# A change to a kernel

A Trainium2 kernel in Tile for eight cores. Each change is traced through the code before it is run; then its result is given, and at the end why.

## The inputs

From the reference program:

~~~python
kernel_name = 'mk_adj_resnorm_d2_adj_256_fabafa'
def setup_float32(seed: int = 0):
    np.random.seed(seed)
    _w = jnp.asarray
    def _rec_inputs():
        import jax
        import jax.numpy as jnp
        _gk = jax.random.key(0)
        x = -0.0002928 + 1 * jax.random.normal(jax.random.fold_in(_gk, 1), (16, 1024, 256), jnp.float32)
        _a = jax.random.bernoulli(jax.random.fold_in(_gk, 2), 0.03125, (1024, 1024))
        _a = jnp.logical_or(_a, jnp.swapaxes(_a, -1, -2))
        _a = jnp.logical_or(_a, jnp.eye(1024, dtype=bool))
        _af = _a.astype(jnp.float32)
        _af = _af * jax.random.uniform(jax.random.fold_in(_gk, 3), (1024, 1024), jnp.float32, 0.05, 5.06092)
        adj = _af
        return x, adj
    x, adj = _rec_inputs()
    def _L0_gnn_setup():
        import jax, jax.numpy as jnp
        import numpy as np
        HEADS = 4
        key = jax.random.key(0)
        k1, k2, k3 = jax.random.split(key, 3)
        B, N, C = (16, 1024, 256)
        x = jax.random.normal(k1, (B, N, C), dtype=jnp.float32)
        para = jnp.ones((1, C, 32, 32), dtype=jnp.float32)
        adj = jax.random.normal(k2, (N, N), dtype=jnp.float32)
        kv_w = jax.random.normal(k3, (C, 2 * C), dtype=jnp.float32) * 0.02
        return {'x': x, 'para': para, 'adj': adj, 'kv_w': kv_w}
    _L0_gnn_all = _L0_gnn_setup()
    _L0_gnn_in = {k: v for k, v in _L0_gnn_all.items() if k in ('para', 'kv_w', )}
    del _L0_gnn_all
    def _L1_gnn_setup():
        import jax, jax.numpy as jnp
        import numpy as np
        EPS = 1e-05
        def _batchnorm(x, gamma, beta):
            mu = jnp.mean(x, axis=0)
            var = jnp.var(x, axis=0)
            return (x - mu) * jax.lax.rsqrt(var + EPS) * gamma + beta
        key = jax.random.key(0)
        ks = jax.random.split(key, 4)
        b, n, d, h, o = (32, 2048, 256, 512, 256)
        features = jax.random.normal(ks[0], (b, n, d), dtype=jnp.float32)
        A = jax.random.uniform(ks[1], (n, n), dtype=jnp.float32)
        lim1 = float(np.sqrt(6.0 / (d + h)))
        W1 = jax.random.uniform(ks[2], (h, d), minval=-lim1, maxval=lim1, dtype=jnp.float32)
        b1 = jnp.zeros((h,), jnp.float32)
        lim2 = float(np.sqrt(6.0 / (h + o)))
        W2 = jax.random.uniform(ks[3], (o, h), minval=-lim2, maxval=lim2, dtype=jnp.float32)
        b2 = jnp.zeros((o,), jnp.float32)
        g1 = jnp.ones((h,), jnp.float32)
        be1 = jnp.zeros((h,), jnp.float32)
        g2 = jnp.ones((o,), jnp.float32)
        be2 = jnp.zeros((o,), jnp.float32)
        return {'features': features, 'A': A, 'W1': W1, 'b1': b1, 'g1': g1, 'be1': be1, 'W2': W2, 'b2': b2, 'g2': g2, 'be2': be2}
    _L1_gnn_all = _L1_gnn_setup()
    _L1_gnn_in = {k: v for k, v in _L1_gnn_all.items() if k in ('W1', 'b1', 'g1', 'be1', 'W2', 'b2', 'g2', 'be2', )}
    del _L1_gnn_all
    return {
        "x": x,
        "adj": adj,
        "L0_gnn_para": _L0_gnn_in["para"],
        "L0_gnn_kv_w": _L0_gnn_in["kv_w"],
        "L1_gnn_W1": _L1_gnn_in["W1"],
        "L1_gnn_b1": _L1_gnn_in["b1"],
        "L1_gnn_g1": _L1_gnn_in["g1"],
        "L1_gnn_be1": _L1_gnn_in["be1"],
        "L1_gnn_W2": _L1_gnn_in["W2"],
        "L1_gnn_b2": _L1_gnn_in["b2"],
        "L1_gnn_g2": _L1_gnn_in["g2"],
        "L1_gnn_be2": _L1_gnn_in["be2"],
    }
def setup_inputs():
    return {k: jnp.asarray(v).astype(jnp.bfloat16) for k, v in setup_float32(0).items()}
~~~

## The kernel

This version passes the check below. Parts that the changes do not touch are left out, as marked.

~~~python
from contextlib import ExitStack
import numpy as np
from concourse import dve_ops, mybir
from concourse.kernels.custom_comms.operand import DstId, remote_transfer
from concourse.libnrt import (
    TRN2_NUM_CORES_PER_NODE,
    PhysicalAddress,
    get_dma_mask_from_physical,
    logical_to_physical_core_id,
)
from concourse.masks import make_identity
NODE = TRN2_NUM_CORES_PER_NODE
BF = mybir.dt.bfloat16
F32 = mybir.dt.float32
ACT = mybir.ActivationFunctionType
ALU = mybir.AluOpType
AX = mybir.AxisListType
B = 2
N = 1024
C = 256
T = 8
H = 4
HD = 64
HID = 512
EPS = 1e-5
FMAX = 3.4028234e38
SM_SCALE = 1.0 * (1.0 + 1e-6) / (np.sqrt(HD) + 1e-6)
PIECES = (2, 2, 4, 4, 4)
WARM1 = 12
BUDGET = 520
FILL = 700
def input_shard_spec():
    return {"x": (("core_a", "core_b", "hbm"), None, None)}
def kernel(tc, ins, outs):
    nc = tc.nc
    out = outs[0]
    x_d, adj_d = ins["x"], ins["adj"]
    ET = mybir.EngineType
    with tc.sbuf_pool(name="keep", bufs=1) as keep, ExitStack() as pstack, ExitStack() as astack:
        psx = astack.enter_context(tc.psum_pool(name="psx", bufs=2))
        pso = astack.enter_context(tc.psum_pool(name="pso", bufs=2))
        psm = astack.enter_context(tc.psum_pool(name="psm", bufs=2))
        def misc(shape=(128, 512)):
            return psm.tile(list(shape), F32, name="misc")
        def xtile():
            return psx.tile([128, 2, 512], F32, name="X")
        def otile(shape=(128, 512)):
            return pso.tile(list(shape), F32, name="O")
        ident = keep.tile([128, 128], BF, name="ident")
        make_identity(nc, ident[:])
        eps_t = keep.tile([128, 1], F32, name="eps_t")
        nc.vector.memset(eps_t[:], EPS)
        x1 = keep.tile([128, B, T, C], BF, name="x1")
        W1T = keep.tile([128, 2, HID], BF, name="W1T")
        W2T = keep.tile([128, 4, C], BF, name="W2T")
        g1 = keep.tile([128, 4], BF, name="g1")
        be1 = keep.tile([128, 4], BF, name="be1")
        g2 = keep.tile([128, 2], BF, name="g2")
        be2 = keep.tile([128, 2], BF, name="be2")
        hraw = keep.tile([128, 4, B, N], BF, name="hraw")
        st1 = keep.tile([128, 4, 2 * B, 6], F32, name="st1")
        with tc.sbuf_pool(name="early", bufs=1) as ep, tc.sbuf_pool(name="work", bufs=2) as wp:
            xs = ep.tile([128, B, T, C], BF, name="xs")
            xT = ep.tile([128, B, 2, N], BF, name="xT")
            adj = ep.tile([128, T, N], BF, name="adj")
            AT = ep.tile([128, T, N], BF, name="AT")
            para = ep.tile([128, 2, N], BF, name="para")
            kvw = ep.tile([128, 2, 2 * C], BF, name="kvw")
            kT = ep.tile([128, B, 2, N], BF, name="kT")
            qT = ep.tile([128, B, 2, N], BF, name="qT")
            va = ep.tile([128, B, T, H, HD + 1], BF, name="va")
            att = ep.tile([128, B, T, C], BF, name="att")
            fs = ep.tile([128, B, T, C], BF, name="fs")
            aggT = ep.tile([128, B, 2, N], BF, name="aggT")
            drow = ep.tile([128, N], F32, name="drow")
            rec = ep.tile([128, B, 4, 2, 2, 2], F32, name="rec")
# ... lines 77 to 97 left out
            invc = ep.tile([128, 128], BF, name="invc")
            nc.vector.memset(invc[:], 1.0 / C)
            onec = ep.tile([128, 1], BF, name="onec")
            nc.vector.memset(onec[:], 1.0)
            warm = fs[:, 0, 0:2, :].rearrange("p t c -> p (t c)")
            nc.gpsimd.memset(warm, 0.0)
            mhalf = ep.tile([128, T], F32, name="mhalf")
            nc.vector.memset(mhalf[:], -0.5)
            ones_f = ep.tile([128, 128], F32, name="ones_f")
            nc.gpsimd.memset(ones_f[:], 1.0)
            nc.gpsimd.memset(va[:, :, :, :, HD : HD + 1], 1.0)
            cn = ep.tile([128, B, T], F32, name="cn")
            ncn = ep.tile([128, B, T], F32, name="ncn")
            nc1 = ep.tile([128, T], F32, name="nc1")
            crow, chalf, W = {}, {}, {}
            def mm(out_ap, lhsT, rhs, start, stop):
                nc.tensor.matmul(out_ap, lhsT=lhsT, rhs=rhs, start=start, stop=stop)
            def rowmean(ps_ap, b, hf):
                for k in range(2):
                    mm(ps_ap, invc[:], xT[:, b, k, hf * 512 : (hf + 1) * 512], k == 0, k == 1)
            def colmean(pc, b, neg):
                for t in range(T):
                    for k in range(2):
                        mm(
                            pc[:, t : t + 1], xT[:, b, k, t * 128 : (t + 1) * 128], invc[:, 0:1],
                            t == 0 and k == 0, t == T - 1 and k == 1,
                        )
                nc.vector.tensor_copy(cn[:, b, :], pc[:, 0:T])
                nc.vector.tensor_scalar(out=ncn[:, b, :], in0=pc[:, 0:T], scalar1=neg, scalar2=None, op0=ALU.mult)
            def q_evac(b, ct, n0, n1, ps_ap):
                nc.vector.custom_op(
                    dve_ops.TENSOR_MUL_SAT, out=qT[:, b, ct, n0:n1], in0=ps_ap, in1=para[:, ct, n0:n1], s0=FMAX, s1=0.0
                )
            def kT_mm(ps_ap, b, hp, n0, n1):
                for k in range(2):
                    mm(ps_ap, kvw[:, k, hp * 128 : (hp + 1) * 128], xT[:, b, k, n0:n1], k == 0, k == 1)
            def v_piece(b, t2):
                ps = misc((128, 2, C))
                for i in range(2):
                    for k in range(2):
                        mm(
                            ps[:, i, :], xT[:, b, k, (2 * t2 + i) * 128 : (2 * t2 + i + 1) * 128],
                            kvw[:, k, C : 2 * C], i == 0 and k == 0, i == 1 and k == 1,
                        )
                evac(va[:, b, 2 * t2 : 2 * t2 + 2, :, 0:HD], ps[:].rearrange("p t (h d) -> p t h d", h=H))
                yield 526
            def kT_piece(b, hp, hf):
                ps = misc()
                kT_mm(ps[:], b, hp, hf * 512, hf * 512 + 512)
                evac(kT[:, b, hp, hf * 512 : hf * 512 + 512], ps[:])
                yield 526
            def u0_abs(t):
                u = wp.tile([128, N], F32, name="u", bufs=3)
                nc.scalar.activation(out=u[:], in_=crow0, func=ACT.Abs, bias=ncn[:, 0, t : t + 1])
                return u, -1.0, 0.0
            def u0_min(t):
                u = wp.tile([128, N], F32, name="u", bufs=3)
                nc.vector.scalar_tensor_tensor(
                    out=u[:], in0=crow0, scalar=cn[:, 0, t : t + 1], in1=chalf[0], op0=ALU.min, op1=ALU.subtract
                )
                return u, 2.0, ncn[:, 0, t : t + 1]
            def w0_sig(u, sc, bias):
                sg = wp.tile([128, N], BF, name="sg", bufs=3)
                nc.scalar.activation(out=sg[:], in_=u[:], func=ACT.Sigmoid, scale=sc, bias=bias)
                return sg
            def w0_mult(t, sg, eng):
                W[0, t] = wp.tile([128, N], BF, name="W", bufs=9)
                eng.tensor_tensor(out=W[0, t][:], in0=sg[:], in1=adj[:, t, :], op=ALU.mult)
            U1 = {}
            def u1_tile(t, how):
                if how == "pool":
                    u = wp.tile([128, N], F32, name="up", bufs=1)
                    nc.gpsimd.tensor_scalar(
                        out=u[:], in0=crow[1][:], scalar1=cn[:, 1, t : t + 1], scalar2=2.0, op0=ALU.min, op1=ALU.mult
                    )
                    nc.gpsimd.tensor_tensor(out=u[:], in0=u[:], in1=crow[1][:], op=ALU.subtract)
                    U1[t] = (u, 0.5, ncn[:, 1, t : t + 1])
                elif how == "act":
                    u = wp.tile([128, N], F32, name="u", bufs=3)
                    nc.scalar.activation(out=u[:], in_=crow[1][:], func=ACT.Abs, bias=nc1[:, t : t + 1])
                    U1[t] = (u, -0.5, 0.0)
                else:
                    u = wp.tile([128, N], F32, name="u", bufs=3)
                    nc.vector.scalar_tensor_tensor(
                        out=u[:], in0=crow[1][:], scalar=cn[:, 1, t : t + 1], in1=chalf[1][:],
                        op0=ALU.min, op1=ALU.subtract,
                    )
                    U1[t] = (u, 1.0, ncn[:, 1, t : t + 1])
            deg = ep.tile([128, T], F32, name="deg")
            dinv = ep.tile([128, T], F32, name="dinv")
            nd = fs[:, 1, 0:4, :].rearrange("p t (a c) -> p (t a) c", a=2)
            ddm = aggT[:, 1, :, :].rearrange("p d n -> p (d n)").bitcast(F32).rearrange("p (t c) -> p t c", t=T)
            noti = ep.tile([128, 128], BF, name="noti")
            nc.gpsimd.tensor_scalar(out=noti[:], in0=ident[:], scalar1=-1.0, scalar2=1.0, op0=ALU.mult, op1=ALU.add)
            def diag_blocks():
                for t in range(T):
                    blk = AT[:, t, t * 128 : (t + 1) * 128]
                    nc.gpsimd.tensor_tensor(out=nd[:, t, :], in0=blk, in1=noti[:], op=ALU.mult)
                for t in range(T):
                    blk = AT[:, t, t * 128 : (t + 1) * 128]
                    nc.gpsimd.tensor_tensor(out=blk, in0=blk, in1=ident[:], op=ALU.add)
            def degrees():
                pd = misc()
                for t in range(T):
                    for k in range(T):
                        mm(pd[:, t : t + 1], adj[:, k, t * 128 : (t + 1) * 128], onec[:], t == 0 and k == 0, False)
                    for k in range(T):
                        src = nd[:, t, :] if k == t else AT[:, k, t * 128 : (t + 1) * 128]
                        mm(pd[:, t : t + 1], src, onec[:], False, t == T - 1 and k == T - 1)
                    yield 460
                nc.vector.tensor_scalar(out=deg[:], in0=pd[:, 0:T], scalar1=1.0, scalar2=None, op0=ALU.add)
                nc.gpsimd.tensor_tensor(out=dinv[:], in0=deg[:], in1=mhalf[:], op=ALU.pow)
                for t in range(T):
                    nc.gpsimd.tensor_scalar(
                        out=ddm[:, t, :], in0=ident[:], scalar1=dinv[:, t : t + 1], scalar2=None, op0=ALU.mult
                    )
            def drow_piece(hf):
                pr = misc()
                for i in range(4):
                    mm(pr[:, i * 128 : (i + 1) * 128], ones_f[:], ddm[:, 4 * hf + i, :], i == 0, i == 3)
                    if i % 2:
                        yield 500
                nc.vector.tensor_copy(drow[:, hf * 512 : (hf + 1) * 512], pr[:])
            def g1_piece(ct, hf):
                ps = misc()
                sl = slice(hf * 512, (hf + 1) * 512)
                for t in range(T):
                    mm(ps[:], xs[:, 1, t, ct * 128 : (ct + 1) * 128], W[1, t][:, sl], t == 0, t == T - 1)
                    if t % 2 == 1:
                        yield 526
                q_evac(1, ct, hf * 512, hf * 512 + 512, ps[:])
            def agg_mm(ps_ap, b, dt, nh, m0, m1):
                for mt in range(m0, m1):
                    mm(
                        ps_ap, fs[:, b, mt, dt * 128 : (dt + 1) * 128], AT[:, mt, nh * 512 : (nh + 1) * 512],
                        mt == 0, mt == T - 1,
                    )
            def agg_evac(b, dt, nh, ps_ap):
                sl = slice(nh * 512, (nh + 1) * 512)
                nc.vector.tensor_tensor(out=aggT[:, b, dt, sl], in0=ps_ap, in1=drow[:, sl], op=ALU.mult)
            def agg_piece(b, dt, nh):
                ps = misc()
                for m in range(0, T, 2):
                    agg_mm(ps[:], b, dt, nh, m, m + 2)
                    yield 526
                agg_evac(b, dt, nh, ps[:])
            def h_mm(ps_ap, b, ht, nh):
                for k in range(2):
                    mm(ps_ap, W1T[:, k, ht * 128 : (ht + 1) * 128], aggT[:, b, k, nh * 512 : (nh + 1) * 512], k == 0, k == 1)
            def h_piece(b, ht, nh):
                ps = misc()
                h_mm(ps[:], b, ht, nh)
                sl = slice(nh * 512, (nh + 1) * 512)
                evac(
                    hraw[:, ht, b, sl], ps[:],
                    (620, lambda: nc.vector.bn_stats(st1[:, ht, b * 2 + nh, :], hraw[:, ht, b, sl])),
                )
                yield 526
            def ln1_stats(b, nq):
                ts2 = slice(nq * 2, nq * 2 + 2)
                nc.vector.tensor_tensor(out=att[:, b, ts2, :], in0=att[:, b, ts2, :], in1=xs[:, b, ts2, :], op=ALU.add)
                s6 = wp.tile([128, 2, 6], F32, name="s6")
                mv = wp.tile([128, 2, 2], F32, name="mv")
                for i in range(2):
                    nc.vector.bn_stats(s6[:, i, :], att[:, b, nq * 2 + i, :])
                for i in range(2):
                    nc.vector.bn_aggr(mv[:, i, :], s6[:, i, :])
                return mv
            def ln1_apply(b, nq, dst, mv, sc, eng):
                for i in range(2):
                    t = nq * 2 + i
                    eng.tensor_scalar(
                        out=dst[:, b, t, :], in0=att[:, b, t, :], scalar1=mv[:, i, 0:1], scalar2=sc[:, i : i + 1],
                        op0=ALU.subtract, op1=ALU.mult,
                    )
            def ln1(b, nq):
                cell = {}
                def stats():
                    mv = cell["mv"] = ln1_stats(b, nq)
                    ve = wp.tile([128, 2], F32, name="ve")
                    nc.gpsimd.tensor_scalar(out=ve[:], in0=mv[:, :, 1], scalar1=EPS, scalar2=None, op0=ALU.add)
                    rs = cell["rs"] = wp.tile([128, 2], F32, name="rs")
                    nc.gpsimd.tensor_tensor(out=rs[:], in0=ve[:], in1=mhalf[:, 0:2], op=ALU.pow)
                    rd = cell["rd"] = wp.tile([128, 2], F32, name="rd")
                    nc.gpsimd.tensor_tensor(out=rd[:], in0=rs[:], in1=dinv[:, nq * 2 : nq * 2 + 2], op=ALU.mult)
                def apply():
                    ln1_apply(b, nq, fs, cell["mv"], cell["rd"], nc.vector)
                    ln1_apply(b, nq, x1, cell["mv"], cell["rs"], nc.gpsimd)
                return [(1250, stats), (0, None), (0, None), (520, apply)]
            def ln1_last(b, nq):
                mv = ln1_stats(b, nq)
                rs = wp.tile([128, 2], F32, name="rs")
                nc.scalar.activation(out=rs[:], in_=mv[:, :, 1], func=ACT.Sqrt, bias=eps_t[:, 0:1])
                nc.vector.reciprocal(rs[:], rs[:])
                rd = wp.tile([128, 2], F32, name="rd")
                nc.vector.tensor_tensor(out=rd[:], in0=rs[:], in1=dinv[:, nq * 2 : nq * 2 + 2], op=ALU.mult)
                ln1_apply(b, nq, fs, mv, rd, nc.vector)
                ln1_apply(b, nq, x1, mv, rs, nc.gpsimd)
            groups = [(b, 2 * h2 + i, hp) for b in range(B) for h2 in range(2) for hp in range(2) for i in range(2)]
            units = [g + (mp,) for g in groups for mp in range(4)]
            NU = len(units)
            Xs, Ps, Os = {}, {}, {}
            def S(u):
                b, nq, hp, mp = units[u]
                Xs[u] = xtile()
                for i in range(2):
                    mt = 2 * mp + i
                    for j in range(2):
                        pj = slice(j * 64, (j + 1) * 64)
                        mm(
                            Xs[u][:, j, i * 256 : (i + 1) * 256], kT[pj, b, hp, mt * 128 : (mt + 1) * 128],
                            qT[pj, b, hp, nq * 256 : (nq + 1) * 256], True, True,
                        )
            def EXP(u):
                Ps[u] = wp.tile([128, 2, 512], BF, name="P", bufs=6)
                nc.scalar.activation(
                    out=Ps[u][:], in_=Xs.pop(u)[:], func=ACT.Exp, scale=SM_SCALE * (2.0 if units[u][0] == 0 else 1.0)
                )
            def PV(u):
                b, nq, hp, mp = units[u]
                if mp == 0:
                    Os[0] = otile((128, 2, 2, HD + 1))
                o, P = Os[0], Ps.pop(u)
                for i in range(2):
                    for j in range(2):
                        for nt in range(2):
                            mm(
                                o[:, j, nt, :], P[:, j, i * 256 + nt * 128 : i * 256 + (nt + 1) * 128],
                                va[:, b, 2 * mp + i, 2 * hp + j, :],
                                mp == 0 and i == 0 and j == 0 and nt == 0, mp == 3 and i == 1 and j == 1 and nt == 1,
                            )
                if mp == 3:
                    r = rec[:, b, nq, hp, :, :]
                    nc.vector.reciprocal(r, o[:, :, :, HD])
                    nc.vector.tensor_tensor(
                        out=att[:, b, nq * 2 : nq * 2 + 2, hp * 128 : (hp + 1) * 128].rearrange(
                            "p t (j d) -> p j t d", j=2
                        ),
                        in0=o[:, :, :, 0:HD], in1=r.unsqueeze(3).broadcast_to([128, 2, 2, HD]), op=ALU.mult,
                    )
                    if hp == 1 and (b, nq) != (1, 3):
                        fill.extend(ln1(b, nq))
            ABS0, ORDER0 = (0, 3, 6), (0, 2, 1, 3, 5, 4, 6, 7)
            with tc.manual_schedule(engines={ET.PE, ET.Activation, ET.DVE}):
                nc.scalar.activation(out=nc1[:, 0:1], in_=eps_t[:], func=ACT.Sigmoid)
                wps = otile()
                for i in range(8):
                    mm(wps[:], warm[:, 0:128], warm, i == 0, i == 7)
                cps = otile()
                colmean(cps, 0, -1.0)
                c0, k0 = xtile(), xtile()
                for hf in range(2):
                    rowmean(c0[:, hf, :], 0, hf)
                crow0 = c0[:].rearrange("p h n -> p (h n)")
                for hf in range(2):
                    kT_mm(k0[:, hf, :], 0, 0, hf * 512, hf * 512 + 512)
                ch0 = wp.tile([128, N], F32, name="chalf", bufs=1)
                nc.scalar.activation(out=ch0[:], in_=crow0, func=ACT.Copy, scale=0.5)
                chalf[0] = ch0[:]
                u, sg = {}, {}
                u[0] = u0_abs(0)
                nc.vector.tensor_copy(kT[:, 0, 0, :], k0[:].rearrange("p h n -> p (h n)"))
                u[1] = u0_min(1)
                sg[0] = w0_sig(*u[0])
                sg[1] = w0_sig(*u[1])
                u[2] = u0_min(2)
                w0_mult(0, sg[0], nc.vector)
                w0_mult(1, sg[1], nc.gpsimd)
                sg[2] = w0_sig(*u[2])
                u[3] = u0_abs(3)
                u[4] = u0_min(4)
                w0_mult(2, sg[2], nc.vector)
                sg[3] = w0_sig(*u[3])
                sg[4] = w0_sig(*u[4])
                u[5] = u0_min(5)
                w0_mult(3, sg[3], nc.vector)
                w0_mult(4, sg[4], nc.gpsimd)
                sg[5] = w0_sig(*u[5])
                u[6] = u0_abs(6)
                u[7] = u0_min(7)
                w0_mult(5, sg[5], nc.vector)
                sg[6] = w0_sig(*u[6])
                sg[7] = w0_sig(*u[7])
                w0_mult(6, sg[6], nc.vector)
                w0_mult(7, sg[7], nc.vector)
                ga = xtile()
                gb = [misc() for _ in range(2)]
                acc = [[ga[:, 0, :], ga[:, 1, :]], [gb[0][:], gb[1][:]]]
                for i, t in enumerate(ORDER0):
# ... lines 387 to 398 left out
                def evac(out_ap, ps, then=None):
                    def on_act():
                        nc.scalar.copy(out=out_ap, in_=ps)
                        if then:
                            fill.append(then)
                    if evac_on_act:
                        flush_act()
                        act_jobs.append(on_act)
                    else:
                        nc.vector.tensor_copy(out_ap, ps)
                        if then:
                            fill.append(then)
                def flush_act():
                    for j in act_jobs:
                        j()
                    act_jobs.clear()
                fill, act_jobs = [], []
                bg = []
                def mean1():
                    pc = misc()
                    colmean(pc, 1, -0.5)
                    nc.vector.tensor_scalar(out=nc1[:], in0=cn[:, 1, :], scalar1=-1.0, scalar2=None, op0=ALU.mult)
                    yield 400
                    crow[1] = wp.tile([128, N], F32, name="crow", bufs=1)
                    chalf[1] = wp.tile([128, N], F32, name="chalf", bufs=1)
                    for hf in range(2):
                        pc = misc()
                        sl = slice(hf * 512, hf * 512 + 512)
                        for k in range(2):
                            mm(pc[:], invc[:], xT[:, 1, k, sl], k == 0, k == 1)
                        nc.vector.tensor_copy(crow[1][:, sl], pc[:])
                        yield 526
                    nc.vector.tensor_scalar(out=chalf[1][:], in0=crow[1][:], scalar1=0.5, scalar2=None, op0=ALU.mult)
                for t2 in range(4):
                    bg.append((0, t2, v_piece(0, t2)))
                bg.append((0, 3, mean1()))
                for hf in range(2):
                    bg.append((0, 4, kT_piece(0, 1, hf)))
                bg.append((4, 10, degrees()))
                for hf in range(2):
                    bg.append((0, 28, kT_piece(1, 0, hf)))
                for hf in range(2):
                    bg.append((14, 24, drow_piece(hf)))
                for t2 in range(4):
                    bg.append((10, 30, v_piece(1, t2)))
                for hf in range(2):
                    bg.append((24, 28 + 18 * hf, g1_piece(0, hf)))
                    if hf == 0:
                        for h2 in range(2):
                            bg.append((24, 36, kT_piece(1, 1, h2)))
                    bg.append((24, 36 + 18 * hf, g1_piece(1, hf)))
                for nh in range(2):
                    for dt in range(2):
                        bg.append((38, NU, agg_piece(0, dt, nh)))
                    for ht in range(4):
                        bg.append((38, NU, h_piece(0, ht, nh)))
                budget = 0.0
                def pull(u, add):
                    nonlocal budget
                    budget = min(budget + add, 1000)
                    while bg and (bg[0][1] <= u or (budget > 0 and bg[0][0] <= u)):
                        if bg[0][0] == 24 and len(w1_done) < T:
                            if bg[0][1] > u:
                                break
                            while len(w1_done) < T:
                                f = fill.pop(0)[1]
                                if f:
                                    f()
                        try:
                            budget -= next(bg[0][2])
                        except StopIteration:
                            bg.pop(0)
                fbudget = 0.0
                def refill(add):
                    nonlocal fbudget
                    fbudget = min(fbudget + add, 1300)
                    while fill and fbudget > 0:
                        cost, f = fill.pop(0)
                        if f is None:
                            break
                        f()
                        fbudget -= cost
                def u1_half(t, hf):
                    sl = slice(hf * 512, (hf + 1) * 512)
                    if hf == 0:
                        U1[t] = (wp.tile([128, N], F32, name="u", bufs=3), 1.0, ncn[:, 1, t : t + 1])
                    nc.vector.scalar_tensor_tensor(
                        out=U1[t][0][:, sl], in0=crow[1][:, sl], scalar=cn[:, 1, t : t + 1], in1=chalf[1][:, sl],
                        op0=ALU.min, op1=ALU.subtract,
                    )
                    if hf == 1:
                        u1_done.add(t)
                def tanh1(t):
                    uu, sc, bias = U1[t]
                    TH[t] = wp.tile([128, N], F32, name="th")
                    nc.scalar.activation(out=TH[t][:], in_=uu[:], func=ACT.Tanh, scale=sc, bias=bias)
                    fill[:0] = [(660, lambda hf=hf: w1_half(t, hf)) for hf in range(2)]
                def w1_half(t, hf):
                    sl = slice(hf * 512, (hf + 1) * 512)
                    if hf == 0:
                        W[1, t] = wp.tile([128, N], BF, name="W", bufs=9)
                    nc.vector.scalar_tensor_tensor(
                        out=W[1, t][:, sl], in0=TH[t][:, sl], scalar=1.0, in1=adj[:, t, sl], op0=ALU.add, op1=ALU.mult
                    )
                    if hf == 1:
                        w1_done.add(t)
                TH, w1_done, u1_done = {}, set(), set()
                how1 = ("act", "dve", "pool", "dve", "act", "pool", "dve", "dve")
                diag_blocks()
                for u in range(NU + 1):
                    if u == 4:
                        u1_tile(2, "pool")
                        u1_tile(5, "pool")
                    t = (u - 2) // 2
                    if 2 < u <= 16 and u % 2 == 0 and t < T and how1[t] == "dve":
                        fill[:0] = [(660, lambda t=t, hf=hf: u1_half(t, hf)) for hf in range(2)]
                    if u < NU:
                        EXP(u)
                    t = (u - 6) // 2
                    if 6 <= u <= 20 and u % 2 == 0:
                        if how1[t] == "act":
                            u1_tile(t, "act")
                        while not (how1[t] != "dve" or t in u1_done) or len(TH) - len(w1_done) > 1:
                            f = fill.pop(0)[1]
                            if f:
                                f()
                        tanh1(t)
                    flush_act()
                    if u + 2 < NU:
                        S(u + 2)
                    evac_on_act = u >= 28
                    refill(FILL)
                    pull(u, BUDGET)
                    if u >= 1:
                        PV(u - 1)
                    if u == 0:
                        q_evac(0, 1, 0, 512, acc[1][0])
                while bg or fill or act_jobs:
                    while bg:
                        for _ in bg[0][2]:
                            pass
                        bg.pop(0)
                    for j in act_jobs:
                        j()
                    act_jobs.clear()
                    while fill:
                        f = fill.pop(0)[1]
                        if f:
                            f()
                astack.close()
                ps8 = pstack.enter_context(tc.psum_pool(name="ps8", bufs=8))
                def bank(shape=(128, 512)):
                    return ps8.tile(list(shape), F32, name="bank")
                ag = {(dt, nh): bank() for nh in range(2) for dt in range(2)}
                for mt in range(6):
                    for nh in range(2):
                        for dt in range(2):
                            agg_mm(ag[dt, nh][:], 1, dt, nh, mt, mt + 1)
                ln1_last(1, 3)
                for nh in range(2):
                    for mt in range(6, T):
                        for dt in range(2):
                            agg_mm(ag[dt, nh][:], 1, dt, nh, mt, mt + 1)
                    for dt in range(2):
                        agg_evac(1, dt, nh, ag[dt, nh][:])
                for nh in range(2):
                    for ht in range(4):
                        ps = bank()
                        h_mm(ps[:], 1, ht, nh)
                        nc.vector.bn_stats(st1[:, ht, 2 + nh, :], ps[:])
                        nc.scalar.copy(out=hraw[:, ht, 1, nh * 512 : (nh + 1) * 512], in_=ps[:])
        def keep_warm(n, src):
            ps = bank()
            for i in range(n):
                nc.tensor.matmul(ps[:], lhsT=ident[:], rhs=src, start=i == 0, stop=i == n - 1)
        def exchange(st, nt, name):
            trip = keep.tile([128, nt, 3], F32, name=f"trip{name}")
            mv = keep.tile([128, nt, 2], F32, name=f"mv{name}")
# ... lines 577 to 581 left out
            slots = keep.tile([128, 8, nt, 3], F32, name=f"slots{name}")
# ... lines 583 to 588 left out
            gm = keep.tile([128, nt, 2], F32, name=f"gm{name}")
# ... lines 590 to 592 left out
        def scale_shift(gm, g, be, nt, name):
            sd = keep.tile([128, nt], F32, name=f"sd{name}")
            nc.scalar.activation(out=sd[:], in_=gm[:, :, 1], func=ACT.Sqrt, bias=eps_t[:, 0:1])
            nc.vector.reciprocal(sd[:], sd[:])
            s = keep.tile([128, nt], F32, name=f"s{name}")
            tn = keep.tile([128, nt], F32, name=f"t{name}")
            nc.vector.tensor_tensor(out=s[:], in0=sd[:], in1=g[:], op=ALU.mult)
            nc.vector.tensor_tensor(out=tn[:], in0=gm[:, :, 0], in1=s[:], op=ALU.mult)
            nc.vector.tensor_tensor(out=tn[:], in0=tn[:], in1=be[:], op=ALU.subtract)
            return s, tn
# ... lines 603 to 605 left out
        with tc.sbuf_pool(name="late", bufs=1) as lp, tc.sbuf_pool(name="lw", bufs=4) as lw:
            npc = len(PIECES)
            off = [sum(PIECES[:i]) for i in range(npc)]
            near = [lp.tile([128, 3, PIECES[i], C], BF, name=f"near{i}") for i in range(npc)]
            far = [lp.tile([128, 4, PIECES[i], C], BF, name=f"far{i}") for i in range(npc)]
            hr = lp.tile([128, 4, B, N], BF, name="hr")
            oraw = lp.tile([128, 2, B * N], BF, name="oraw")
            yT = lp.tile([128, 2, B * N], BF, name="yT")
            fin = [lp.tile([128, PIECES[i], C], BF, name=f"fin{i}") for i in range(npc)]
            st2 = lp.tile([128, 2, 4, 6], F32, name="st2")
            hv = hraw[:].rearrange("p h b n -> p h (b n)")
            hrv = hr[:].rearrange("p h b n -> p h (b n)")
            t1 = keep.tile([128, 4], F32, name="t1")
# ... lines 619 to 651 left out
            ) as cc:
                for pc in range(npc):
# ... lines 654 to 659 left out
                    for q in range(PIECES[pc] // 2):
                        ps2 = bank((128, 2, C))
                        s6 = lw.tile([128, 2, 6], F32, name="s6l")
                        mv = lw.tile([128, 2, 2], F32, name="mvl")
# ... lines 664 to 679 left out
                        sd = lw.tile([128, 2], F32, name="sdl")
                        nm = lw.tile([128, 2], F32, name="nml")
# ... lines 682 to 715 left out
            def put(i, ranks):
                for r in ranks:
                    src = fin[i][:] if r == 0 else near[i][:, r - 1, :, :] if r < 4 else far[i][:, r - 4, :, :]
                    nc.sync.dma_start(out=ov[:, r, off[i] : off[i] + PIECES[i], :], in_=src)
# ... lines 720 to 730 left out
def recv_total(arm, ranks):
    lg0 = arm.logical % NODE - arm.logical % 8
    dst = logical_to_physical_core_id(lg0, arm.node_id_4, trn_type="TRN2")
    total = 0
    for r in ranks:
        src = logical_to_physical_core_id(lg0 + r, arm.node_id_4, trn_type="TRN2")
        total += bin(get_dma_mask_from_physical(src, dst)).count("1")
    return total
~~~

## The check

Each version is built for the chip and then run in the instruction-level simulator with its race detector on. The run must end, and the outputs must be finite and agree with the reference within bounds. A version can fail by a data race, a semaphore race, a deadlock, NaN or inf, wrong values, a read of memory that it has not written, or a refusal by the build. The simulator fills memory that was never written with NaN and refuses most reads of bytes that still belong to an earlier tile. Tile gives a tile its slot at its first write; tiles of one tag take their slots in the order in which the code first writes them, while other ready work may be reordered; a deadlock over slots is found when the kernel is built. The race detector takes semaphore waits and drains, with what follows from them, as order. Queue order serves between TensorE's matmuls and transposes, except in the row-tile case below; on another engine it does not order a compute instruction's write after an earlier compute instruction's read, whatever the distance. It also counts as data races, when nothing orders them, two engines on one PSUM bank and 32-partition quadrant, reads included; two matmuls from different row tiles of one tiling mode into one bank and quadrant; and two Pool instructions in which different Q7 cores both read or both write the same 16 partitions, the cores being counted from each operand's start partition. A wait on an engine's compute instruction covers its earlier compute instructions. Most reads of SBUF or PSUM bytes last written under another tensor's name are refused, padding included.

## Change 1, to the kernel above

~~~diff
--- before.py
+++ after.py
@@ -38,14 +38,14 @@
     ET = mybir.EngineType
     with tc.sbuf_pool(name="keep", bufs=1) as keep, ExitStack() as pstack, ExitStack() as astack:
         psx = astack.enter_context(tc.psum_pool(name="psx", bufs=2))
-        pso = astack.enter_context(tc.psum_pool(name="pso", bufs=2))
+        pso = astack.enter_context(tc.psum_pool(name="pso", bufs=1))
         psm = astack.enter_context(tc.psum_pool(name="psm", bufs=2))
         def misc(shape=(128, 512)):
             return psm.tile(list(shape), F32, name="misc")
         def xtile():
             return psx.tile([128, 2, 512], F32, name="X")
-        def otile(shape=(128, 512)):
-            return pso.tile(list(shape), F32, name="O")
+        def otile():
+            return pso.tile([128, 2, 512], F32, name="O")
         ident = keep.tile([128, 128], BF, name="ident")
         make_identity(nc, ident[:])
         eps_t = keep.tile([128, 1], F32, name="eps_t")
@@ -110,6 +110,8 @@
             ncn = ep.tile([128, B, T], F32, name="ncn")
             nc1 = ep.tile([128, T], F32, name="nc1")
             crow, chalf, W = {}, {}, {}
+            def utile(t):
+                return hraw[:, t % 4, :, :].rearrange("p b n -> p (b n)").bitcast(F32)
             def mm(out_ap, lhsT, rhs, start, stop):
                 nc.tensor.matmul(out_ap, lhsT=lhsT, rhs=rhs, start=start, stop=stop)
             def rowmean(ps_ap, b, hf):
@@ -147,42 +149,34 @@
                 evac(kT[:, b, hp, hf * 512 : hf * 512 + 512], ps[:])
                 yield 526
             def u0_abs(t):
-                u = wp.tile([128, N], F32, name="u", bufs=3)
-                nc.scalar.activation(out=u[:], in_=crow0, func=ACT.Abs, bias=ncn[:, 0, t : t + 1])
+                u = utile(t)
+                nc.scalar.activation(out=u, in_=crow0, func=ACT.Abs, bias=ncn[:, 0, t : t + 1])
                 return u, -1.0, 0.0
             def u0_min(t):
-                u = wp.tile([128, N], F32, name="u", bufs=3)
+                u = utile(t)
                 nc.vector.scalar_tensor_tensor(
-                    out=u[:], in0=crow0, scalar=cn[:, 0, t : t + 1], in1=chalf[0], op0=ALU.min, op1=ALU.subtract
+                    out=u, in0=crow0, scalar=cn[:, 0, t : t + 1], in1=chalf[0], op0=ALU.min, op1=ALU.subtract
                 )
                 return u, 2.0, ncn[:, 0, t : t + 1]
             def w0_sig(u, sc, bias):
-                sg = wp.tile([128, N], BF, name="sg", bufs=3)
-                nc.scalar.activation(out=sg[:], in_=u[:], func=ACT.Sigmoid, scale=sc, bias=bias)
+                sg = wp.tile([128, N], BF, name="sg", bufs=4)
+                nc.scalar.activation(out=sg[:], in_=u, func=ACT.Sigmoid, scale=sc, bias=bias)
                 return sg
             def w0_mult(t, sg, eng):
                 W[0, t] = wp.tile([128, N], BF, name="W", bufs=9)
                 eng.tensor_tensor(out=W[0, t][:], in0=sg[:], in1=adj[:, t, :], op=ALU.mult)
             U1 = {}
             def u1_tile(t, how):
+                u = utile(t)
                 if how == "pool":
-                    u = wp.tile([128, N], F32, name="up", bufs=1)
                     nc.gpsimd.tensor_scalar(
-                        out=u[:], in0=crow[1][:], scalar1=cn[:, 1, t : t + 1], scalar2=2.0, op0=ALU.min, op1=ALU.mult
+                        out=u, in0=crow[1][:], scalar1=cn[:, 1, t : t + 1], scalar2=2.0, op0=ALU.min, op1=ALU.mult
                     )
-                    nc.gpsimd.tensor_tensor(out=u[:], in0=u[:], in1=crow[1][:], op=ALU.subtract)
+                    nc.gpsimd.tensor_tensor(out=u, in0=u, in1=crow[1][:], op=ALU.subtract)
                     U1[t] = (u, 0.5, ncn[:, 1, t : t + 1])
-                elif how == "act":
-                    u = wp.tile([128, N], F32, name="u", bufs=3)
-                    nc.scalar.activation(out=u[:], in_=crow[1][:], func=ACT.Abs, bias=nc1[:, t : t + 1])
+                else:
+                    nc.scalar.activation(out=u, in_=crow[1][:], func=ACT.Abs, bias=nc1[:, t : t + 1])
                     U1[t] = (u, -0.5, 0.0)
-                else:
-                    u = wp.tile([128, N], F32, name="u", bufs=3)
-                    nc.vector.scalar_tensor_tensor(
-                        out=u[:], in0=crow[1][:], scalar=cn[:, 1, t : t + 1], in1=chalf[1][:],
-                        op0=ALU.min, op1=ALU.subtract,
-                    )
-                    U1[t] = (u, 1.0, ncn[:, 1, t : t + 1])
             deg = ep.tile([128, T], F32, name="deg")
             dinv = ep.tile([128, T], F32, name="dinv")
             nd = fs[:, 1, 0:4, :].rearrange("p t (a c) -> p (t a) c", a=2)
@@ -316,24 +310,31 @@
             def PV(u):
                 b, nq, hp, mp = units[u]
                 if mp == 0:
-                    Os[0] = otile((128, 2, 2, HD + 1))
+                    Os[0] = otile()
                 o, P = Os[0], Ps.pop(u)
                 for i in range(2):
-                    for j in range(2):
-                        for nt in range(2):
-                            mm(
-                                o[:, j, nt, :], P[:, j, i * 256 + nt * 128 : i * 256 + (nt + 1) * 128],
-                                va[:, b, 2 * mp + i, 2 * hp + j, :],
-                                mp == 0 and i == 0 and j == 0 and nt == 0, mp == 3 and i == 1 and j == 1 and nt == 1,
-                            )
+                    mt = 2 * mp + i
+                    for nt in range(2):
+                        for swap in range(2):
+                            for half in range(2):
+                                j = half ^ swap
+                                pj = slice(half * 64, (half + 1) * 64)
+                                first = mp == 0 and i == 0 and nt == 0 and swap == 0
+                                last = mp == 3 and i == 1 and nt == 1 and swap == 1
+                                mm(
+                                    o[:, j, nt * (HD + 1) : (nt + 1) * (HD + 1)],
+                                    P[pj, j, i * 256 + nt * 128 : i * 256 + (nt + 1) * 128],
+                                    va[pj, b, mt, 2 * hp + j, :], first, last,
+                                )
                 if mp == 3:
                     r = rec[:, b, nq, hp, :, :]
-                    nc.vector.reciprocal(r, o[:, :, :, HD])
+                    ov_ = o[:, :, 0 : 2 * (HD + 1)].rearrange("p j (t d) -> p j t d", t=2)
+                    nc.vector.reciprocal(r, ov_[:, :, :, HD])
                     nc.vector.tensor_tensor(
                         out=att[:, b, nq * 2 : nq * 2 + 2, hp * 128 : (hp + 1) * 128].rearrange(
                             "p t (j d) -> p j t d", j=2
                         ),
-                        in0=o[:, :, :, 0:HD], in1=r.unsqueeze(3).broadcast_to([128, 2, 2, HD]), op=ALU.mult,
+                        in0=ov_[:, :, :, 0:HD], in1=r.unsqueeze(3).broadcast_to([128, 2, 2, HD]), op=ALU.mult,
                     )
                     if hp == 1 and (b, nq) != (1, 3):
                         fill.extend(ln1(b, nq))
@@ -341,9 +342,9 @@
             with tc.manual_schedule(engines={ET.PE, ET.Activation, ET.DVE}):
                 nc.scalar.activation(out=nc1[:, 0:1], in_=eps_t[:], func=ACT.Sigmoid)
                 wps = otile()
+                cps = misc()
                 for i in range(8):
-                    mm(wps[:], warm[:, 0:128], warm, i == 0, i == 7)
-                cps = otile()
+                    mm(wps[:, 0, :], warm[:, 0:128], warm, i == 0, i == 7)
                 colmean(cps, 0, -1.0)
                 c0, k0 = xtile(), xtile()
                 for hf in range(2):
@@ -430,8 +431,8 @@
                         yield 526
                     nc.vector.tensor_scalar(out=chalf[1][:], in0=crow[1][:], scalar1=0.5, scalar2=None, op0=ALU.mult)
                 for t2 in range(4):
-                    bg.append((0, t2, v_piece(0, t2)))
-                bg.append((0, 3, mean1()))
+                    bg.append((0, 2 * (t2 // 2), v_piece(0, t2)))
+                bg.append((0, 2, mean1()))
                 for hf in range(2):
                     bg.append((0, 4, kT_piece(0, 1, hf)))
                 bg.append((4, 10, degrees()))
@@ -442,11 +443,11 @@
                 for t2 in range(4):
                     bg.append((10, 30, v_piece(1, t2)))
                 for hf in range(2):
-                    bg.append((24, 28 + 18 * hf, g1_piece(0, hf)))
+                    bg.append((24, 28 + 16 * hf, g1_piece(0, hf)))
                     if hf == 0:
                         for h2 in range(2):
                             bg.append((24, 36, kT_piece(1, 1, h2)))
-                    bg.append((24, 36 + 18 * hf, g1_piece(1, hf)))
+                    bg.append((24, 36 + 16 * hf, g1_piece(1, hf)))
                 for nh in range(2):
                     for dt in range(2):
                         bg.append((38, NU, agg_piece(0, dt, nh)))
@@ -455,7 +456,7 @@
                 budget = 0.0
                 def pull(u, add):
                     nonlocal budget
-                    budget = min(budget + add, 1000)
+                    budget = min(budget + add, 1500)
                     while bg and (bg[0][1] <= u or (budget > 0 and bg[0][0] <= u)):
                         if bg[0][0] == 24 and len(w1_done) < T:
                             if bg[0][1] > u:
@@ -471,7 +472,7 @@
                 fbudget = 0.0
                 def refill(add):
                     nonlocal fbudget
-                    fbudget = min(fbudget + add, 1300)
+                    fbudget = min(fbudget + add, 2000)
                     while fill and fbudget > 0:
                         cost, f = fill.pop(0)
                         if f is None:
@@ -481,7 +482,7 @@
                 def u1_half(t, hf):
                     sl = slice(hf * 512, (hf + 1) * 512)
                     if hf == 0:
-                        U1[t] = (wp.tile([128, N], F32, name="u", bufs=3), 1.0, ncn[:, 1, t : t + 1])
+                        U1[t] = (utile(t), 1.0, ncn[:, 1, t : t + 1])
                     nc.vector.scalar_tensor_tensor(
                         out=U1[t][0][:, sl], in0=crow[1][:, sl], scalar=cn[:, 1, t : t + 1], in1=chalf[1][:, sl],
                         op0=ALU.min, op1=ALU.subtract,
@@ -491,7 +492,7 @@
                 def tanh1(t):
                     uu, sc, bias = U1[t]
                     TH[t] = wp.tile([128, N], F32, name="th")
-                    nc.scalar.activation(out=TH[t][:], in_=uu[:], func=ACT.Tanh, scale=sc, bias=bias)
+                    nc.scalar.activation(out=TH[t][:], in_=uu, func=ACT.Tanh, scale=sc, bias=bias)
                     fill[:0] = [(660, lambda hf=hf: w1_half(t, hf)) for hf in range(2)]
                 def w1_half(t, hf):
                     sl = slice(hf * 512, (hf + 1) * 512)
@@ -503,19 +504,22 @@
                     if hf == 1:
                         w1_done.add(t)
                 TH, w1_done, u1_done = {}, set(), set()
-                how1 = ("act", "dve", "pool", "dve", "act", "pool", "dve", "dve")
+                how1 = ("act", "dve", "pool", "dve", "pool", "act", "pool", "dve")
                 diag_blocks()
-                for u in range(NU + 1):
+                for u in range(0, NU + 2, 2):
                     if u == 4:
                         u1_tile(2, "pool")
-                        u1_tile(5, "pool")
-                    t = (u - 2) // 2
-                    if 2 < u <= 16 and u % 2 == 0 and t < T and how1[t] == "dve":
+                    if u == 10:
+                        u1_tile(4, "pool")
+                    if u == 14:
+                        u1_tile(6, "pool")
+                    t = u // 2 - 1
+                    if u >= 4 and t < T and how1[t] == "dve":
                         fill[:0] = [(660, lambda t=t, hf=hf: u1_half(t, hf)) for hf in range(2)]
                     if u < NU:
                         EXP(u)
-                    t = (u - 6) // 2
-                    if 6 <= u <= 20 and u % 2 == 0:
+                    t = u // 2 - 3
+                    if 0 <= t < T:
                         if how1[t] == "act":
                             u1_tile(t, "act")
                         while not (how1[t] != "dve" or t in u1_done) or len(TH) - len(w1_done) > 1:
@@ -526,11 +530,18 @@
                     flush_act()
                     if u + 2 < NU:
                         S(u + 2)
+                    if u >= 2:
+                        PV(u - 1)
                     evac_on_act = u >= 28
-                    refill(FILL)
-                    pull(u, BUDGET)
-                    if u >= 1:
-                        PV(u - 1)
+                    refill(2 * FILL)
+                    pull(u, 2 * BUDGET)
+                    if u < NU:
+                        EXP(u + 1)
+                    flush_act()
+                    if u + 3 < NU:
+                        S(u + 3)
+                    if u < NU:
+                        PV(u)
                     if u == 0:
                         q_evac(0, 1, 0, 512, acc[1][0])
                 while bg or fill or act_jobs:
~~~

### Trace

1. The hunks, in order.
   - `pso` goes from 2 slots to 1, and `otile` becomes [128, 2, 512] F32, two banks.
   - `utile(t)` is new: an F32 view of `hraw[:, t % 4]`. It replaces tags `u` and `up` in `u0_abs`, `u0_min`, `u1_tile` and `u1_half`. `sg` gets 4 slots.
   - `u1_tile` loses its DVE arm.
   - `PV` splits each 128-row contraction into two 64-row halves, with indices `half`, `swap` and `j = half ^ swap`. The evacuation reads through `ov_`.
   - `cps` moves to tag `misc`, and the warm-up writes `wps[:, 0, :]`.
   - Deadlines in `bg`, the budget caps and `how1` change.
   - The unit loop steps by 2, with `PV(u - 1)` moved before the refill and `EXP(u + 1)`, `S(u + 3)`, `PV(u)` after the pull.

2. PSUM space. `psx` holds 2 slots of [128, 2, 512] F32: 4096 bytes per partition, 2 banks each, so 4. `pso` holds 1 slot of 2 banks. `psm` holds 2 of one bank. The sum is 4 + 2 + 2 = 8 banks, exactly what exists. In SBUF, tags `u` (3 × 4096) and `up` (4096) go and one `sg` slot (2048) comes, so use shrinks.

3. Does the single `O` slot lock up? `wps` is written by eight matmuls and never read, so it is released after them. `PV(0)` takes the slot next. `PV(3)` issues the reciprocal and the multiply on DVE; `PV(4)` first writes the next tile after those two in program order. PE waits for DVE work written earlier, and that work needs only earlier PE matmuls. No cycle arises.

4. The `utile` bytes. `hraw[:, k]` is 2 × 1024 bf16 = 4096 bytes, which is 1024 F32, so the view fits.
   - Stage 0: `u[4]` reuses row 0 after `sg[0] = w0_sig(*u[0])`; `u[5]` comes after `sg[1]`, `u[6]` after `sg[2]`, `u[7]` after `sg[3]`.
   - Stage 1: tanh for t runs at u = 2t + 6. Row 0: t = 0 is read at u = 6, t = 4 written at u = 10. Row 2: t = 2 is read at 10, t = 6 written at 14. Row 1: t = 1 is read at 8, t = 5 written at 16. Row 3: t = 3 is read at 12, t = 7 queued at 16.
   - `h_piece` writes `hraw` from u = 38 on, after the last tanh at 20.
   
   All of this is one tensor, whose accesses Tile orders across engines. The view closes.

5. The unit loop. u runs 0, 2, …, 64 with NU = 64.
   - First trip: `pull(0, 1040)` runs `v_piece(0, 0)` and the now forced `v_piece(0, 1)`, leaving −12. `PV(0)` then has `va` tiles 0 and 1.
   - u = 2: `PV(1)` needs tiles 2 and 3, already issued. Pieces 2 and 3 and `mean1` are forced at u = 2, before `PV(2)`, before `PV(3)` at u = 4, and before the Pool arm reads `crow[1]` at u = 4.
   - Middle trip, u = 30: `flush_act()` precedes `S(32)`, and `kT_piece(1, 0)` and `g1_piece(0, 0)` had deadline 28. `S(48)` is issued at u = 46, after deadline 44; `S(56)` at 54, after 52.
   - Last trip, u = 64: only `PV(63)` runs; `EXP`, `S` and `PV(64)` are fenced off by `u < NU`, `u + 2 < NU` and `u + 3 < NU`.
   
   `X` needs two slots, and `S(u + 2)` follows `EXP(u)`, `S(u + 3)` follows `EXP(u + 1)`. Coverage is right.

6. `misc` at u = 0: `gb[0]` is held until `q_evac(0, 1, 0, 512, acc[1][0])`, now after two `v_piece` calls instead of one. Each is evacuated by DVE at once, so both can pass through the other slot in turn. The use of `gb[1]` lies partly in the omitted lines after `ORDER0`.

7. The arithmetic of the new `PV`. For fixed mt, nt and j, the four trips give (swap, half, j) = (0,0,0), (0,1,1), (1,0,1), (1,1,0). Each j receives both halves, so the 128-row sum is whole. `first` is true at swap = 0, once for j = 0 and once for j = 1. Each bank thus gets one clear, and it comes first in that bank. nt = 1 columns 65–129 then find clear bits and overwrite. The values and flags are sound if the writes are ordered.

8. Are they ordered? `o[:, j, …]` is 512 F32 per j, so j = 0 is one bank and j = 1 the next. The output spans all 128 partitions, hence all four quadrants. The operands `P[pj, j, …]` and `va[pj, b, mt, 2 * hp + j, :]` start at partition 0 for half 0 and partition 64 for half 1: two different row tiles of one 64-row mode.
   
   Second trip: row tile 64 writes bank 1, columns 0–64. Third trip, immediately behind it: row tile 0 writes bank 1, the same columns. Fourth trip: row tile 64 writes bank 0, which row tile 0 wrote in the first.
   
   The Trainium skill, on PSUM, states that different row tiles cannot access one bank at the same time, that software must synchronise them, and that such pairs raise a collision or give wrong sums. Between these trips there is no instruction of another engine and no wait; both are TensorE instructions writing one tile.

9. Can something close step 8? Tile gives two TensorE instructions queue order only, which serves except across row tiles; its remedy is a separate PSUM tile per row tile, and here both row tiles share the tile `o`. In-order MATMUL completion on TensorE does not help, because the check takes no queue order across row tiles. The swap does separate the pair issued together, trips 1 and 2, onto two banks, but trips 2 and 3 meet in bank 1. For contrast, `S` uses `pj` from j and writes `[:, j, …]`, so there each bank belongs to one row tile. The suspicion stands.

10. Does it recur, or could a wait happen to sit between? In `PV(0)` trips 2 and 3 read `P` and `va` already waited for by trips 1 and 2: one EXP wrote all of `P`, and one evacuation both `va` tiles. Trip 3 therefore needs no new wait. The same pair appears for every i and nt of all 64 units.

11. Remaining places. The evacuation view `ov_` covers columns 0–129 as (2, 65), and `HD` = 64 picks the sum column; every one of these was written. The DVE multiply has one PSUM input, `ov_`, and one SBUF input, `r`. For `ln1`, `degrees` is forced at u = 10, before the stats queued by `PV(11)` at u = 12. The last apply for b = 0 is queued by `PV(31)` at u = 32 and reached by u = 36, before `agg_piece` at 38.

12. Weighing. Nothing found stops the build: banks, slots and program order hold. The first fault met is in `PV(0)`, trips 2 and 3, where row tiles 64 and 0 write one bank and the same quadrants with no semaphore between. It is there on every schedule. A data race on a PSUM bank is the forecast; wrong sums would only be its consequence.

Verdict before the run: it fails with a data race (chance of passing: 4 in 100).

### Result

The version failed with a data race.

~~~text
concourse.bass_interp.WorkerRaceCondition: Worker process crashed during simulation: 1 (exit code 1), 2 (exit code 1), 3 (exit code 1), 4 (exit code 1), 5 (exit code 1), 6 (exit code 1), 7 (exit code 1), 8 (exit code 1)
Worker 1 raised bass_rust.PsumBankConflict: PSUM bank conflict (core 0): PE WRITE(O_353) and the earlier PE WRITE(O_353) both use PSUM bank 5, partitions 0-31, and nothing orders them: the earlier instruction is PE instruction #180 and engine PE is only synchronized with PE instructions through #160. PSUM collision: two Tensor Engine matmuls from different row tiles (stationary operands at SBUF partitions 64 and 0, tiling mode 64x128) write the same PSUM bank quadrant (partitions 0-127 and 0-127) without ordering. The PE array runs different row tiles of one tiling mode concurrently; on trn2 t [cut]
Prior Instruction I-355 :  PE Matmult out=[dt.float32@O_353_set+512:[[1024, 128], [1, 65]]] in=[dt.bfloat16@va_136_set+266305:[[4160, 64], [1, 65]], dt.bfloat16@P_327_set+66048:[[1024, 64], [1, 128]]] start_tensor_calc=True stop_tensor_calc=False tile_size=(64, 128) tile_position=(64, 0) ldweights=False  layer=timed_kernel
Current Instruction I-356 :  PE Matmult out=[dt.float32@O_353_set+512:[[1024, 128], [1, 65]]] in=[dt.bfloat16@va_136_set+65:[[4160, 64], [1, 65]], dt.bfloat16@P_327_set+512:[[1024, 64], [1, 128]]] start_tensor_calc=False stop_tensor_calc=False tile_size=(64, 128) tile_position=(0, 0) ldweights=False  layer=timed_kernel
Prior Instruction Traceback:
File "kernel.py", line 544, in kernel
PV(u)
File "kernel.py", line 324, in PV
mm(
File "kernel.py", line 116, in mm
nc.tensor.matmul(out_ap, lhsT=lhsT, rhs=rhs, start=start, stop=stop)
~~~

## Trying a fix

Steps 8 and 10 found it: I-355 (partitions from 64) and I-356 (from 0) both write `O_353` at offset 512, PSUM bank 5, unordered. The message is cut after that. Each row tile needs its own bank, with the partial sums added afterwards; `S` already separates its banks.

~~~diff
--- before.py
+++ after.py
@@ -323,5 +323,5 @@
                                 last = mp == 3 and i == 1 and nt == 1 and swap == 1
                                 mm(
-                                    o[:, j, nt * (HD + 1) : (nt + 1) * (HD + 1)],
+                                    o[:, half, (2 * j + nt) * (HD + 1) : (2 * j + nt + 1) * (HD + 1)],
                                     P[pj, j, i * 256 + nt * 128 : i * 256 + (nt + 1) * 128],
                                     va[pj, b, mt, 2 * hp + j, :], first, last,
@@ -329,5 +329,8 @@
                 if mp == 3:
                     r = rec[:, b, nq, hp, :, :]
-                    ov_ = o[:, :, 0 : 2 * (HD + 1)].rearrange("p j (t d) -> p j t d", t=2)
+                    osum = wp.tile([128, 4 * (HD + 1)], F32, name="osum")
+                    nc.vector.tensor_copy(osum[:], o[:, 1, 0 : 4 * (HD + 1)])
+                    nc.vector.tensor_tensor(out=osum[:], in0=osum[:], in1=o[:, 0, 0 : 4 * (HD + 1)], op=ALU.add)
+                    ov_ = osum[:].rearrange("p (j t d) -> p j t d", j=2, t=2)
                     nc.vector.reciprocal(r, ov_[:, :, :, HD])
                     nc.vector.tensor_tensor(
~~~

Bank `half` is now written by one row tile only. It holds 260 F32 of 512, and `first` still clears each bank once, before its other writes. The add takes one PSUM input. `osum` costs 2 x 1056 bytes, less than tags `u` and `up` freed. PSUM stays at 8 banks. The remaining risk is a second fault from the new unit loop or the left-out lines, hidden until now. Chance of passing: 85 in 100.

The patched version passed the check.

In this run, with the bank chosen by `half`, the check finds no race, and slots and values hold; the patched version was not run on a chip. The patch cures the fault without a wait between the matmuls of a group and keeps the 64-row halves. It gives up evacuating straight from PSUM: each group needs a copy and an add on DVE. `swap` no longer separates banks. The other hunks were not tested alone.

## Why change 1 failed

The rule that decides the case is in the Trainium skill's PSUM text: different row tiles may not write one PSUM bank and quadrant at once, and software has to keep them apart. Queue order on TensorE does not do so. Before the change `PV` was protected because each of its matmuls contracted all 128 rows, which left no second row tile to run beside it.

A chip would be harmed: the Trainium skill's PSUM text reports error 1004 for two row tiles writing one bank and quadrant at four or more fp32 columns per matmul; each writes 65 here.

The trace in hindsight. The forecast was right, by the real cause. Steps 8 to 10 decided it.

Step 5 holds in its first-trip arithmetic: 1040 − 2 × 526 = −12. Step 7 has a slip of wording, "for fixed mt, nt and j": its four trips are those of fixed mt and nt, and j varies among them. Its list of trips and its conclusion about the sums are right.

Step 11 has two times wrong. Recounting the fill budget with its cap of 2000 puts the last apply for b = 0 at u = 40, not by 36. The pull budget reaches the first `agg_piece` at u = 44, not 38, so the order that the step needs still holds, and the patched version's pass agrees with that.

Step 6 rested partly on left-out lines around `ORDER0`. The failing run showed that the build got past slots and space, closing steps 2 and 3 as far as building goes; the patched version's pass closes the doubt of step 6 too, since `misc` and the unit loop are the same there.

To carry over. When matmuls run in different row tiles of one tiling mode, check that no two of them from different row tiles write one PSUM bank and quadrant with only TensorE queue order between them. Choosing the bank by the row tile is one way to ensure it.
